# Ordering of the Vector engine's and the Scalar engine's PSUM reads in the delta-rule triangular solve

A Trainium2 kernel in raw Bass, reviewed for correctness before it was run.

## The reference

~~~python
import numpy as np
import jax
import jax.numpy as jnp
def _softmax(x, axis=-1):
    return jax.nn.softmax(x, axis=axis)
def _gelu(x):
    return jax.nn.gelu(x, approximate=True)
def _silu(x):
    return jax.nn.silu(x)
def _sigmoid(x):
    return jax.nn.sigmoid(x)
def _layernorm(x, axis=-1, eps=1e-05):
    m = jnp.mean(x, axis=axis, keepdims=True)
    v = jnp.var(x, axis=axis, keepdims=True)
    return (x - m) / jnp.sqrt(v + eps)
def _scatter_add(tgt, idx, src, axis=0):
    return tgt.at[idx].add(src)
def _segment_sum(src, seg, n):
    return jax.ops.segment_sum(src, seg, n)
kernel_name = 'mk_audio_tower_d1_tok_aud1d512_r4_948a04'
def setup_inputs(seed: int=0):
    np.random.seed(seed)
    _w = jnp.asarray
    def _rec_inputs():
        import jax
        import jax.numpy as jnp
        _rk = jax.random.key(seed)
        x = -0.00238186 + 1.00146 * jax.random.normal(jax.random.fold_in(_rk, 1), (64, 5000), jnp.float32)
        return x
    x = _rec_inputs()
    def _L0_tok_setup():
        import jax, jax.numpy as jnp
        import numpy as np
        B, E, G, P = (8, 16, 5000, 128)
        MASK_DENSITY = 0.1
        key = jax.random.key(seed)
        k_x, k_w, k_m = jax.random.split(key, 3)
        x = jax.random.normal(k_x, (B, G), dtype=jnp.float32)
        weight = jax.random.normal(k_w, (E, G, P), dtype=jnp.float32) * 0.01
        bias = jnp.zeros((E, P), dtype=jnp.float32)
        mask = (jax.random.uniform(k_m, (G, P)) < MASK_DENSITY).astype(jnp.float32)
        return {'x': x, 'weight': weight, 'bias': bias, 'mask': mask}
    _L0_tok_all = _L0_tok_setup()
    _L0_tok_in = {k: v for k, v in _L0_tok_all.items() if k in ('weight', 'bias', 'mask')}
    del _L0_tok_all
    def _L0_attn_setup():
        import jax, jax.numpy as jnp
        import numpy as np
        B, S, IN, HID, H, D, FF = (8, 512, 128, 128, 8, 64, 512)
        EPS = 1e-05
        def layer_norm(x, g, b):
            m = jnp.mean(x, axis=-1, keepdims=True)
            v = jnp.mean(jnp.square(x - m), axis=-1, keepdims=True)
            return (x - m) * jax.lax.rsqrt(v + EPS) * g + b
        def delta_rule(q, k, v, beta):
            def step(W, inp):
                qt, kt, vt, bt = inp
                wk = jnp.einsum('bhde,bhe->bhd', W, kt)
                v_new = bt * (vt - wk)
                W = W + jnp.einsum('bhd,bhe->bhde', v_new, kt)
                out = jnp.einsum('bhde,bhe->bhd', W, qt)
                return (W, out)
            bsz = q.shape[1]
            W0 = jnp.zeros((bsz, H, D, D), dtype=q.dtype)
            _, outs = jax.lax.scan(step, W0, (q, k, v, beta))
            return outs
        def fast_ff(x, ln_g, ln_b, slow_w, out_w):
            slen, bsz, _ = x.shape
            h = layer_norm(x, ln_g, ln_b)
            qkvb = jnp.einsum('sbi,oi->sbo', h, slow_w).reshape(slen, bsz, H, 3 * D + 1)
            q, k, v, beta = jnp.split(qkvb, [D, 2 * D, 3 * D], axis=-1)
            q = jax.nn.softmax(q, axis=-1)
            k = jax.nn.softmax(k, axis=-1)
            beta = jax.nn.sigmoid(beta)
            attn = delta_rule(q, k, v, beta)
            o = jnp.einsum('sbd,od->sbo', attn.reshape(slen, bsz, H * D), out_w)
            return x + o
        def ffn(x, ln_g, ln_b, w1, b1, w2, b2):
            h = layer_norm(x, ln_g, ln_b)
            h = jax.nn.relu(jnp.einsum('sbi,fi->sbf', h, w1) + b1)
            return x + jnp.einsum('sbf,of->sbo', h, w2) + b2
        key = jax.random.key(seed)
        ks = jax.random.split(key, 8)
        s = 0.02
        return {'x': jax.random.normal(ks[0], (B, S, IN), jnp.float32), 'ip_w': s * jax.random.normal(ks[1], (HID, IN), jnp.float32), 'ip_b': jnp.zeros((HID,), jnp.float32), 'fw_ln_g': jnp.ones((2, HID), jnp.float32), 'fw_ln_b': jnp.zeros((2, HID), jnp.float32), 'fw_slow_w': s * jax.random.normal(ks[2], (2, H * (3 * D + 1), HID), jnp.float32), 'fw_out_w': s * jax.random.normal(ks[3], (2, HID, H * D), jnp.float32), 'ff_ln_g': jnp.ones((HID,), jnp.float32), 'ff_ln_b': jnp.zeros((HID,), jnp.float32), 'ff_w1': s * jax.random.normal(ks[4], (FF, HID), jnp.float32), 'ff_b1': jnp.zeros((FF,), jnp.float32), 'ff_w2': s * jax.random.normal(ks[5], (HID, FF), jnp.float32), 'ff_b2': jnp.zeros((HID,), jnp.float32)}
    _L0_attn_all = _L0_attn_setup()
    _L0_attn_in = {k: v for k, v in _L0_attn_all.items() if k in ('ip_w', 'ip_b', 'fw_ln_g', 'fw_ln_b', 'fw_slow_w', 'fw_out_w', 'ff_ln_g', 'ff_ln_b', 'ff_w1', 'ff_b1', 'ff_w2', 'ff_b2')}
    del _L0_attn_all
    def _L0_ffn_setup():
        import jax, jax.numpy as jnp
        import numpy as np
        import math
        D_MODEL = 128
        N_EXPERTS = 128
        TOP_K = 8
        N_HEADS = 8
        D_KEYS = 128
        HALF = D_KEYS // 2
        N_BATCH, T_SEQ = (2, 512)
        key = jax.random.key(seed)
        k1, k2, k3, k4, k5, k6 = jax.random.split(key, 6)
        queries = jax.random.normal(k1, (N_BATCH, T_SEQ, D_MODEL), dtype=jnp.float32)
        bound_q = 1.0 / math.sqrt(D_MODEL)
        Wq = jax.random.uniform(k2, (N_HEADS * D_KEYS, D_MODEL), minval=-bound_q, maxval=bound_q, dtype=jnp.float32)
        bq = jax.random.uniform(k3, (N_HEADS * D_KEYS,), minval=-bound_q, maxval=bound_q, dtype=jnp.float32)
        bound_k = 1.0 / math.sqrt(HALF)
        keys = jax.random.uniform(k4, (N_HEADS, 2, N_EXPERTS, HALF), minval=-bound_k, maxval=bound_k, dtype=jnp.float32)
        std = D_MODEL ** (-0.5)
        w_down_embed = std * jax.random.normal(k5, (N_EXPERTS * N_EXPERTS, D_MODEL), dtype=jnp.float32)
        w_up_embed = std * jax.random.normal(k6, (N_EXPERTS * N_EXPERTS, D_MODEL), dtype=jnp.float32)
        return {'queries': queries, 'Wq': Wq, 'bq': bq, 'keys': keys, 'w_down_embed': w_down_embed, 'w_up_embed': w_up_embed}
    _L0_ffn_all = _L0_ffn_setup()
    _L0_ffn_in = {k: v for k, v in _L0_ffn_all.items() if k in ('Wq', 'bq', 'keys', 'w_down_embed', 'w_up_embed')}
    del _L0_ffn_all
    return {'x': x, 'L0_tok_weight': _L0_tok_in['weight'], 'L0_tok_bias': _L0_tok_in['bias'], 'L0_tok_mask': _L0_tok_in['mask'], 'L0_attn_ip_w': _L0_attn_in['ip_w'], 'L0_attn_ip_b': _L0_attn_in['ip_b'], 'L0_attn_fw_ln_g': _L0_attn_in['fw_ln_g'], 'L0_attn_fw_ln_b': _L0_attn_in['fw_ln_b'], 'L0_attn_fw_slow_w': _L0_attn_in['fw_slow_w'], 'L0_attn_fw_out_w': _L0_attn_in['fw_out_w'], 'L0_attn_ff_ln_g': _L0_attn_in['ff_ln_g'], 'L0_attn_ff_ln_b': _L0_attn_in['ff_ln_b'], 'L0_attn_ff_w1': _L0_attn_in['ff_w1'], 'L0_attn_ff_b1': _L0_attn_in['ff_b1'], 'L0_attn_ff_w2': _L0_attn_in['ff_w2'], 'L0_attn_ff_b2': _L0_attn_in['ff_b2'], 'L0_ffn_Wq': _L0_ffn_in['Wq'], 'L0_ffn_bq': _L0_ffn_in['bq'], 'L0_ffn_keys': _L0_ffn_in['keys'], 'L0_ffn_w_down_embed': _L0_ffn_in['w_down_embed'], 'L0_ffn_w_up_embed': _L0_ffn_in['w_up_embed']}
def reference(x, L0_tok_weight, L0_tok_bias, L0_tok_mask, L0_attn_ip_w, L0_attn_ip_b, L0_attn_fw_ln_g, L0_attn_fw_ln_b, L0_attn_fw_slow_w, L0_attn_fw_out_w, L0_attn_ff_ln_g, L0_attn_ff_ln_b, L0_attn_ff_w1, L0_attn_ff_b1, L0_attn_ff_w2, L0_attn_ff_b2, L0_ffn_Wq, L0_ffn_bq, L0_ffn_keys, L0_ffn_w_down_embed, L0_ffn_w_up_embed):
    import jax
    import jax.numpy as jnp
    def _L0_tok_ref(x, weight, bias, mask):
        import jax, jax.numpy as jnp
        import numpy as np
        B, E, G, P = (8, 16, 5000, 128)
        MASK_DENSITY = 0.1
        W = weight * mask[None, :, :]
        out = jnp.einsum('bg,egp->bep', x, W)
        return out + bias[None, :, :]
    def _L0_attn_ref(x, ip_w, ip_b, fw_ln_g, fw_ln_b, fw_slow_w, fw_out_w, ff_ln_g, ff_ln_b, ff_w1, ff_b1, ff_w2, ff_b2):
        import jax, jax.numpy as jnp
        import numpy as np
        B, S, IN, HID, H, D, FF = (8, 512, 128, 128, 8, 64, 512)
        EPS = 1e-05
        def layer_norm(x, g, b):
            m = jnp.mean(x, axis=-1, keepdims=True)
            v = jnp.mean(jnp.square(x - m), axis=-1, keepdims=True)
            return (x - m) * jax.lax.rsqrt(v + EPS) * g + b
        def delta_rule(q, k, v, beta):
            def step(W, inp):
                qt, kt, vt, bt = inp
                wk = jnp.einsum('bhde,bhe->bhd', W, kt)
                v_new = bt * (vt - wk)
                W = W + jnp.einsum('bhd,bhe->bhde', v_new, kt)
                out = jnp.einsum('bhde,bhe->bhd', W, qt)
                return (W, out)
            bsz = q.shape[1]
            W0 = jnp.zeros((bsz, H, D, D), dtype=q.dtype)
            _, outs = jax.lax.scan(step, W0, (q, k, v, beta))
            return outs
        def fast_ff(x, ln_g, ln_b, slow_w, out_w):
            slen, bsz, _ = x.shape
            h = layer_norm(x, ln_g, ln_b)
            qkvb = jnp.einsum('sbi,oi->sbo', h, slow_w).reshape(slen, bsz, H, 3 * D + 1)
            q, k, v, beta = jnp.split(qkvb, [D, 2 * D, 3 * D], axis=-1)
            q = jax.nn.softmax(q, axis=-1)
            k = jax.nn.softmax(k, axis=-1)
            beta = jax.nn.sigmoid(beta)
            attn = delta_rule(q, k, v, beta)
            o = jnp.einsum('sbd,od->sbo', attn.reshape(slen, bsz, H * D), out_w)
            return x + o
        def ffn(x, ln_g, ln_b, w1, b1, w2, b2):
            h = layer_norm(x, ln_g, ln_b)
            h = jax.nn.relu(jnp.einsum('sbi,fi->sbf', h, w1) + b1)
            return x + jnp.einsum('sbf,of->sbo', h, w2) + b2
        out = jnp.einsum('bsi,hi->bsh', x, ip_w) + ip_b
        out = out.transpose(1, 0, 2)
        out = fast_ff(out, fw_ln_g[0], fw_ln_b[0], fw_slow_w[0], fw_out_w[0])
        out = ffn(out, ff_ln_g, ff_ln_b, ff_w1, ff_b1, ff_w2, ff_b2)
        out = fast_ff(out, fw_ln_g[1], fw_ln_b[1], fw_slow_w[1], fw_out_w[1])
        return out.transpose(1, 0, 2)
    def _L0_ffn_ref(queries, Wq, bq, keys, w_down_embed, w_up_embed):
        import jax, jax.numpy as jnp
        import numpy as np
        import math
        D_MODEL = 128
        N_EXPERTS = 128
        TOP_K = 8
        N_HEADS = 8
        D_KEYS = 128
        HALF = D_KEYS // 2
        N_BATCH, T_SEQ = (2, 512)
        N, T, D = queries.shape
        H, E, K = (N_HEADS, N_EXPERTS, TOP_K)
        q_tok = queries.reshape(-1, D)
        qh = q_tok @ Wq.T + bq
        qh = qh.reshape(-1, H, 2, HALF)
        sub_scores = jnp.einsum('nhcf,hcef->nhce', qh, keys)
        s, idx = jax.lax.top_k(sub_scores, K)
        all_scores = (s[:, :, 0, :, None] + s[:, :, 1, None, :]).reshape(-1, H, K * K)
        all_idx = (idx[:, :, 0, :, None] * E + idx[:, :, 1, None, :]).reshape(-1, H, K * K)
        best_s, best_pos = jax.lax.top_k(all_scores, K)
        indices = jnp.take_along_axis(all_idx, best_pos, axis=-1)
        w_down = w_down_embed[indices]
        w_up = w_up_embed[indices]
        x = jnp.einsum('nd,nhkd->nhk', q_tok, w_down)
        x = jax.nn.gelu(x)
        vals = x * jax.nn.softmax(best_s, axis=-1)
        out = jnp.einsum('nhk,nhkd->nd', vals, w_up)
        return out.reshape(N, T, D)
    h = _L0_tok_ref(x, L0_tok_weight, L0_tok_bias, L0_tok_mask)
    h = h + _L0_attn_ref(_layernorm(h, axis=-1), L0_attn_ip_w, L0_attn_ip_b, L0_attn_fw_ln_g, L0_attn_fw_ln_b, L0_attn_fw_slow_w, L0_attn_fw_out_w, L0_attn_ff_ln_g, L0_attn_ff_ln_b, L0_attn_ff_w1, L0_attn_ff_b1, L0_attn_ff_w2, L0_attn_ff_b2)
    h = h + _L0_ffn_ref(_layernorm(h, axis=-1), L0_ffn_Wq, L0_ffn_bq, L0_ffn_keys, L0_ffn_w_down_embed, L0_ffn_w_up_embed)
    return h
_drawn_inputs = setup_inputs
def setup_inputs(seed=0):
    import zlib
    import numpy as np
    out = dict(_drawn_inputs(seed))
    spreads = {'L0_tok_bias': (0.0, 0.1),
     'L0_attn_ip_b': (0.0, 0.1),
     'L0_attn_fw_ln_g': (1.0, 0.6),
     'L0_attn_fw_ln_b': (0.0, 0.577),
     'L0_attn_ff_ln_g': (1.0, 0.2),
     'L0_attn_ff_ln_b': (0.0, 0.1),
     'L0_attn_ff_b1': (0.0, 0.1),
     'L0_attn_ff_b2': (0.0, 0.1)}
    factors = {}
    for name, (base, spread) in spreads.items():
        noise = np.random.default_rng([zlib.crc32(name.encode()), seed]).standard_normal(out[name].shape)
        drawn = base * np.exp(spread * noise) if base else spread * noise
        out[name] = jnp.asarray(drawn.astype(out[name].dtype))
    for name, factor in factors.items():
        out[name] = (out[name] * factor).astype(out[name].dtype)
    return out
~~~

## The kernel before

This version failed with a data race:

~~~text
PsumBankConflict: PSUM bank conflict (core 0): DVE READ(ps) and the earlier Activation READ(ps) both use PSUM bank 4, partitions 0-31, and nothing orders them: the earlier instruction is Activation instruction #36 and engine DVE is only synchronized with Activation instructions through #35. Two engines may not access one 2048-byte PSUM bank within the same 32-partition quadrant at the same time, reads included and whether or not their bytes overlap (here partitions 0-127 on Activation and 0-127 on DVE): the bank is one single-ported RAM per partition and the hardware does not arbitrate. On trn2 the NEFF runs to completion and NRT reports TRAINIUM_NC_ERROR_TYPE_PSUM_COLLISION (NRT_EXEC_COMPLETED_WITH_ERR, code 1004), a colliding read can return corrupted data and a colliding Activation or DVE write is mostly dropped; measured for every pairing of a PE write, an Activation read or write and a DVE read or write in one block, clean across quadrants and across banks. Order the two with a semaphore wait, or put them on different banks. (neuron-cc's scheduler fences such pairs, in a pass concourse does not run; Tile serializes the accesses to each PSUM bank.)
Prior Instruction I-582 : ACT Activation wait:S[product0]>=1 out=[dt.float32@u_raw0_set:[[512, 128], [1, 512]]] in=[dt.float32@ps_set+2048:[[4096, 128], [1, 512]], 0, 1, 0] func=ActivationFunctionType.Copy  update:S[moved_c0]++1
[cut]
~~~

~~~python
from contextlib import ExitStack
import numpy as np
import concourse.bass as bass
from concourse import mybir
F32 = mybir.dt.float32
U32 = mybir.dt.uint32
I32 = mybir.dt.int32
ALU = mybir.AluOpType
ACT = mybir.ActivationFunctionType
AX = mybir.AxisListType
B, G = 64, 5000
S, P = 16, 128
H, D = 8, 64
HP = H // 2
FC = 4
K = 8
SLOTS = H * K
TILES = B * S // P
GP = 125
GC = G // GP
CG = 4
WG = GC // CG
RING = 4
EPS = 1e-5
QKV = 3 * H * D + H
OFF = {}
_at = 0
for _name, _n in (("ip", P), ("slow0", QKV), ("slow1", QKV), ("out0", HP * P), ("out1", HP * P),
                  ("w1", FC * P), ("w2", FC * P), ("wq", H * P), ("keys", H * P),
                  ("g0", 1), ("b0", 1), ("g1", 1), ("b1", 1), ("gf", 1), ("bf", 1), ("fb1", FC), ("bq", H)):
    OFF[_name] = _at
    _at += _n
PACKED = _at
(P_U, P_L, P_S, P_A2, P_T4, P_T4T, P_A4, P_T8T, P_Y, P_W, P_Z) = range(1, 12)
PRODUCTS = 11
(V_T2T, V_U8, V_T2, V_S, V_A2, V_A4, V_R) = range(1, 8)
MOVED_V = 7
(C_U, C_T4, C_T4T, C_T8T, C_Y, C_Z) = range(1, 7)
MOVED_C = 6
NORMS = 5
CHUNKS = 4
CS = SLOTS // CHUNKS
def build(nc, weight, x_t, mask, packed, bias, rows, fconst, iconst, table, h_dram, out):
    with ExitStack() as ctx:
        def sb(name, shape, dt=F32):
            return ctx.enter_context(nc.sbuf_tensor(name, shape, dt))
        def sem(name):
            return ctx.enter_context(nc.semaphore(name))
        mats = sb("mats", [P, PACKED])
        bias_sb = sb("bias_sb", [P, P])
        rows_sb = sb("rows_sb", [P, 2 * P])
        fc_sb = sb("fc_sb", [P, 3 * P + K])
        ic_sb = sb("ic_sb", [P, 4 * P], I32)
        mask_mem = sb("mask_mem", [P, GC * P])
        x_mem = sb("x_mem", [P, GC * B])
        mask_sb, x_sb = mask_mem[0:GP, :], x_mem[0:GP, :]
        ring = sb("ring", [P, RING, S // 2 * CG * P])
        rows_got = ring[:, :, :].rearrange("p r (s n) -> p (r s) n", n=2 * P)
        h_cols = sb("h_cols", [P, 2, 512])
        h_tok = sb("h_tok", [P, TILES, P])
        ident = fc_sb[:, 0:P]
        mask_u8 = fc_sb[:, P:2 * P]
        mask_s = fc_sb[:, 2 * P:3 * P]
        iota8 = fc_sb[:, 3 * P:3 * P + K]
        m1, m1t, m2, m4 = (ic_sb[:, P * n:P * (n + 1)] for n in range(4))
        def mat(name, n, w=P):
            return mats[:, OFF[name] + n * w:OFF[name] + (n + 1) * w]
        stats = sb("stats", [P, 6])
        mv = sb("mv", [P, 2])
        var = sb("var", [P, 1])
        rs = sb("rs", [P, 1])
        rs2 = sb("rs2", [P, 1])
        normed = sb("normed", [P, P])
        normed_t = sb("normed_t", [P, P])
        h0 = sb("h0", [P, P])
        xs = sb("xs", [P, P])
        xs2 = sb("xs2", [P, P])
        ff = x_mem[:, (H + HP) * P:(H + HP + FC) * P].rearrange("p (n q) -> p n q", n=FC)
        nmax = sb("nmax", [P, 2 * H])
        esum = sb("esum", [P, 2 * H])
        rsum = sb("rsum", [P, 2 * H])
        tb = sb("tb", [P, H])
        beta = sb("beta", [P, H])
        rb = sb("rb", [P, H])
        rrb = sb("rrb", [P, H])
        eqk = sb("eqk", [P, 2 * H, D])
        ekc = sb("ekc", [P, H, D])
        rhs_v = sb("rhs_v", [P, H, D])
        eq_t = sb("eq_t", [P, HP, P])
        ek_t = sb("ek_t", [P, HP, P])
        ekc_t = sb("ekc_t", [P, HP, P])
        def halves(name, width=P):
            return [sb(f"{name}{f}", [P, HP, width]) for f in range(2)]
        u_raw, u8, s_m = halves("u_raw"), halves("u8"), halves("s_m")
        t2, t2t, a2, a4 = halves("t2_"), halves("t2t_"), halves("a2_"), halves("a4_")
        t4, t4t, t8t = halves("t4_"), halves("t4t_"), halves("t8t_")
        y, r2, z = halves("y", D), halves("r2_", D), halves("z", D)
        o_t = x_mem[:, H * P:H * P + HP * P].rearrange("p (i q) -> p i q", i=HP)
        qh_t = x_mem[:, 0:H * P].rearrange("p (h q) -> p h q", h=H)
        best = sb("best", [P, 2, H, K])
        besti = sb("besti", [P, 2, H, K], U32)
        bestf = sb("bestf", [P, 2, H, K])
        top = sb("top", [P, H, K])
        topi = sb("topi", [P, H, K], U32)
        pos = sb("pos", [P, 2, SLOTS], U32)
        posf = sb("posf", [P, 2, SLOTS])
        half_i = sb("half_i", [P, 2, SLOTS])
        shifted = sb("shifted", [P, H, K])
        w_exp = sb("w_exp", [P, H, K])
        w_sum = sb("w_sum", [P, H])
        w_rec = sb("w_rec", [P, H])
        w_next = sb("w_next", [P, SLOTS])
        idx_next = sb("idx_next", [P, SLOTS], U32)
        w_now = sb("w_now", [P, SLOTS])
        idx_now = sb("idx_now", [P, SLOTS], U32)
        q_now = sb("q_now", [P, P])
        h_now = sb("h_now", [P, P])
        prod = mask_mem[:, 0:CS * P].rearrange("p (s q) -> p s q", s=CS)
        xd = sb("xd", [P, CS])
        g1, g2 = sb("g1_", [P, CS]), sb("g2_", [P, CS])
        g3, g4 = sb("g3_", [P, CS]), sb("g4_", [P, CS])
        th = sb("th", [P, CS])
        val = sb("val", [P, CS])
        diag = mask_mem[:, CS * P:2 * CS * P].rearrange("p (s q) -> p s q", s=CS)
        cand = mask_mem[:, 2 * CS * P:2 * CS * P + H * K * K].rearrange("p (h a b) -> p h a b", h=H, a=K)
        hot = mask_mem[:, 2 * CS * P + H * K * K:2 * CS * P + 2 * H * K * K].rearrange("p (s a) -> p s a", a=K)
        ps = ctx.enter_context(nc.psum_tensor("ps", [P, 8 * 512], F32))
        def bank(n, lo=0, hi=512):
            return ps[:, 512 * n + lo:512 * n + hi]
        SOLVE = ((4, 5, 6), (0, 1, 3))
        UP = 7
        w_landed = [sem(f"w_landed{n}") for n in range(RING)]
        x_landed, mask_landed, mats_landed = sem("x_landed"), sem("mask_landed"), sem("mats_landed")
        consts_landed = sem("consts_landed")
        masked, w_used, h_summed, h_copied = sem("masked"), sem("w_used"), sem("h_summed"), sem("h_copied")
        h_stored, h_loaded = sem("h_stored"), sem("h_loaded")
        v_done = sem("v_done")
        c_done = sem("c_done")
        setup_done = sem("setup_done")
        norm_ready, norm_turned, norm_moved = sem("norm_ready"), sem("norm_turned"), sem("norm_moved")
        proj_ready = sem("proj_ready")
        qk_ready, v_ready, nmax_ready = sem("qk_ready"), sem("v_ready"), sem("nmax_ready")
        tb_ready, e_ready, eq_ready, ekc_ready = sem("tb_ready"), sem("e_ready"), sem("eq_ready"), sem("ekc_ready")
        ek_turned, eq_turned, ekc_turned = sem("ek_turned"), sem("eq_turned"), sem("ekc_turned")
        ek_moved, eq_moved, ekc_moved = sem("ek_moved"), sem("eq_moved"), sem("ekc_moved")
        product = [sem(f"product{f}") for f in range(2)]
        moved_v = [sem(f"moved_v{f}") for f in range(2)]
        moved_c = [sem(f"moved_c{f}") for f in range(2)]
        rhs_ready = sem("rhs_ready")
        o_ready, o_moved, att_ready = sem("o_ready"), sem("o_moved"), sem("att_ready")
        ff1_ready, ff1_moved, ff2_ready = sem("ff1_ready"), sem("ff1_moved"), sem("ff2_ready")
        qh_ready, qh_moved, scores_ready = sem("qh_ready"), sem("qh_moved"), sem("scores_ready")
        top_shifted, top_exped, idx_ready = sem("top_shifted"), sem("top_exped"), sem("idx_ready")
        got = [sem(f"got{n}") for n in range(CHUNKS)]
        u_ready, th_ready, val_ready, diag_ready, up_done = (sem("u_ready"), sem("th_ready"), sem("val_ready"),
                                                             sem("diag_ready"), sem("up_done"))
        out_ready, out_stored = sem("out_ready"), sem("out_stored")
        def at(t, a_tile, n):
            return t * a_tile + n
        def al(t, l, a_layer, n):
            return t * (2 * a_layer) + (l * a_layer + n)
        block = ctx.enter_context(nc.Block())
        @block.sync
        def _(sp):
            sp.dma_start(x_sb[:, :], x_t).then_inc(x_landed, 16)
            w_view = weight.rearrange("e (p c) q -> p e (c q)", p=GP)
            for n in range(2 * WG):
                grp, half = n // 2, n % 2
                if n == 1:
                    sp.dma_start(mask_sb[:, :], mask.rearrange("(p c) q -> p (c q)", p=GP)).then_inc(mask_landed, 16)
                if n >= RING:
                    sp.wait_ge(w_used, n - RING + 1)
                sp.dma_start(ring[0:GP, n % RING, :].rearrange("p (e k) -> p e k", e=S // 2),
                             w_view[:, S // 2 * half:S // 2 * (half + 1), CG * P * grp:CG * P * (grp + 1)]
                             ).then_inc(w_landed[n % RING], 16)
            h_view = h_dram.rearrange("b (f j i) q -> j b f (i q)", f=2, j=2)
            sp.wait_ge(h_copied, 2)
            for j in range(2):
                sp.dma_start(h_view[j], h_cols[B * j:B * (j + 1), :, :]).then_inc(h_stored, 16)
            sp.wait_ge(h_stored, 32)
            sp.dma_start(h_tok[:, :, :], h_dram.rearrange("(t a) e q -> (a e) t q", t=TILES)).then_inc(h_loaded, 16)
            out_view = out.rearrange("(t a) e q -> t (a e) q", t=TILES)
            with sp.Fori(0, TILES) as t:
                sp.wait_ge(out_ready, t + 1)
                sp.dma_start(out_view[bass.ds(t, 1), :, :].rearrange("t p q -> p (t q)"),
                             h_tok[:, bass.ds(t, 1), :].rearrange("p t q -> p (t q)")).then_inc(out_stored, 16)
            sp.wait_ge(out_stored, 16 * TILES)
        @block.gpsimd
        def _(pool):
            def gather(t, first):
                pool.wait_ge(idx_ready, t + 1)
                for c in range(CHUNKS):
                    if not first:
                        pool.wait_ge(up_done, at(t, CHUNKS, c + 1 - CHUNKS))
                    pool.nop(nofuse=True)
                    for s in range(CS * c, CS * (c + 1)):
                        pool.indirect_dma_start(
                            out=rows_got[:, s, :], out_offset=None, in_=table,
                            in_offset=bass.IndirectOffsetOnAxis(ap=idx_now[:, s:s + 1], axis=0)
                        ).then_inc(got[c], 16)
            gather(0, True)
            with pool.Fori(1, TILES) as t:
                gather(t, False)
        @block.scalar
        def _(act):
            act.dma_start(fc_sb[:, :], fconst).then_inc(consts_landed, 16)
            act.dma_start(ic_sb[:, :], iconst).then_inc(consts_landed, 16)
            for n in range(P // S):
                act.dma_start(bias_sb[S * n:S * (n + 1), :], bias).then_inc(consts_landed, 16)
            act.dma_start(rows_sb[:, :], rows.partition_broadcast(P)).then_inc(consts_landed, 16)
            act.dma_start(mats[:, :], packed).then_inc(mats_landed, 16)
            act.wait_ge(consts_landed, 16 * (3 + P // S))
            act.wait_ge(mats_landed, 16)
            for f in range(2):
                act.wait_ge(h_summed, f + 1)
                nc.scalar.activation(h_cols[:, f, :], bank(f), ACT.Copy).then_inc(h_copied, 1)
            def move_norm(t, n, g=None, b=None):
                act.wait_ge(norm_turned, at(t, NORMS, n + 1))
                if g is None:
                    nc.scalar.activation(normed_t[:, :], bank(6, 0, P), ACT.Copy).then_inc(norm_moved, 1)
                else:
                    nc.scalar.activation(normed_t[:, :], bank(6, 0, P), ACT.Identity,
                                         bias=mat(b, 0, 1), scale=mat(g, 0, 1)).then_inc(norm_moved, 1)
            def layer_start(t, l):
                act.wait_ge(v_ready, al(t, l, 1, 1))
                nc.scalar.activation(tb[:, :], bank(3, 0, H), ACT.Tanh, scale=0.5).then_inc(tb_ready, 1)
                act.wait_ge(nmax_ready, al(t, l, 1, 1))
                for j in (*range(H, 2 * H), *range(H)):
                    nc.scalar.activation(eqk[:, j, :], ps[:, D * j:D * (j + 1)], ACT.Exp, bias=nmax[:, j:j + 1],
                                         accum_out=esum[:, j:j + 1]).then_inc(e_ready, 1)
                act.wait_ge(ek_turned, al(t, l, 1, 1))
                nc.scalar.activation(ek_t[:, :, :], bank(1), ACT.Copy).then_inc(ek_moved, 1)
                act.wait_ge(eq_turned, al(t, l, 1, 1))
                nc.scalar.activation(eq_t[:, :, :], bank(0), ACT.Copy).then_inc(eq_moved, 1)
            def layer_solve(t, l):
                def move(f, p, dst, src):
                    act.wait_ge(product[f], al(t, l, PRODUCTS, p))
                    nc.scalar.activation(dst[f][:, :, :], src, ACT.Copy).then_inc(moved_c[f], 1)
                for f in range(2):
                    move(f, P_U, u_raw, bank(SOLVE[f][0]))
                for f in range(2):
                    move(f, P_T4, t4, bank(SOLVE[f][0]))
                    move(f, P_T4T, t4t, bank(SOLVE[f][1]))
                for f in range(2):
                    move(f, P_T8T, t8t, bank(SOLVE[f][1]))
                for f in range(2):
                    move(f, P_Y, y, bank(SOLVE[f][0], 0, HP * D))
                for f in range(2):
                    move(f, P_Z, z, bank(SOLVE[f][0], 0, HP * D))
            def feed_forward(t):
                act.wait_ge(ff1_ready, t + 1)
                for n in range(FC):
                    nc.scalar.activation(ff[:, n, :], bank(0, P * n, P * (n + 1)), ACT.Relu,
                                         bias=mat("fb1", n, 1)).then_inc(ff1_moved, 1)
            def routing(t):
                act.wait_ge(qh_ready, t + 1)
                for h in range(H):
                    nc.scalar.activation(qh_t[:, h, :], ps[:, 4 * 512 + P * h:4 * 512 + P * (h + 1)], ACT.Identity,
                                         bias=mat("bq", h, 1)).then_inc(qh_moved, 1)
                act.wait_ge(top_shifted, t + 1)
                nc.scalar.activation(w_exp[:, :, :], shifted[:, :, :], ACT.Exp).then_inc(top_exped, 1)
            def combine(t, c):
                act.wait_ge(u_ready, at(t, CHUNKS, c + 1))
                nc.scalar.activation(th[:, :], g3[:, :], ACT.Tanh, scale=0.7978845608028654).then_inc(th_ready, 1)
                act.wait_ge(val_ready, at(t, CHUNKS, c + 1))
                if c >= 1:
                    act.wait_ge(up_done, at(t, CHUNKS, c))
                for k in range(CS):
                    last = nc.scalar.activation(diag[:, k, :], ident, ACT.Copy, scale=val[:, k:k + 1])
                last.then_inc(diag_ready, 1)
            def attend(t, chunk):
                move_norm(t, 0)
                move_norm(t, 1, "g0", "b0")
                layer_start(t, 0)
                chunk(0)
                layer_solve(t, 0)
                chunk(1)
                move_norm(t, 2, "gf", "bf")
                feed_forward(t)
                move_norm(t, 3, "g1", "b1")
                layer_start(t, 1)
                chunk(2)
                layer_solve(t, 1)
                move_norm(t, 4)
                routing(t)
                chunk(3)
            attend(0, lambda c: None)
            with act.Fori(1, TILES) as t:
                attend(t, lambda c: combine(t - 1, c))
            for c in range(CHUNKS):
                combine(TILES - 1, c)
        @block.vector
        def _(dve):
            v = nc.vector
            count = {v_done: 0, c_done: 0}
            a_tile = {v_done: 0, c_done: 0}
            def did(instruction, s=v_done):
                count[s] += 1
                return instruction.then_inc(s, 1)
            def settle(t, s=v_done, alone=False):
                dve.wait_ge(s, at(t, a_tile[s], count[s]))
                if alone:
                    dve.nop(nofuse=True)
            def hold():
                dve.nop(nofuse=True)
            dve.wait_ge(consts_landed, 16 * (3 + P // S))
            for dst in (*t2, *t2t, *a2, *a4):
                v.tensor_copy(dst[:, :, :], ident.unsqueeze(1).broadcast_to([P, HP, P])).then_inc(setup_done, 1)
            dve.wait_ge(mask_landed, 16)
            for n in range(2 * WG):
                grp = n // 2
                w = ring[0:GP, n % RING, :].rearrange("p (e k) -> p e k", e=S // 2)
                m = mask_sb[:, CG * P * grp:CG * P * (grp + 1)]
                dve.wait_ge(w_landed[n % RING], 16 * (n // RING + 1))
                v.tensor_tensor(w, w, m.unsqueeze(1).broadcast_to([GP, S // 2, CG * P]), ALU.mult).then_inc(masked, 1)
            dve.wait_ge(setup_done, 8)
            dve.wait_ge(h_loaded, 16)
            dve.wait_ge(mats_landed, 16)
            def layer_norm(t, src):
                did(v.bn_stats(stats[:, :], src))
                settle(t, alone=True)
                did(v.bn_aggr(mv[:, :], stats[:, :]))
                settle(t)
                did(v.tensor_scalar(var[:, :], mv[:, 1:2], EPS, None, ALU.add))
                settle(t)
                did(v.tensor_scalar(rs2[:, :].bitcast(I32), var[:, :].bitcast(I32), 1, None, ALU.arith_shift_right))
                settle(t)
                did(v.tensor_scalar(rs[:, :].bitcast(I32), rs2[:, :].bitcast(I32), -1.0, float(0x5F3759DF),
                                    ALU.mult, ALU.add))
                settle(t)
                for _ in range(4):
                    did(v.scalar_tensor_tensor(rs2[:, :], rs[:, :], var[:, :], rs[:, :], ALU.mult, ALU.mult))
                    settle(t)
                    did(v.tensor_scalar(rs2[:, :], rs2[:, :], -0.5, 1.5, ALU.mult, ALU.add))
                    settle(t)
                    did(v.tensor_tensor(rs[:, :], rs[:, :], rs2[:, :], ALU.mult))
                    settle(t)
                v.tensor_scalar(normed[:, :], src, mv[:, 0:1], rs[:, :], ALU.subtract, ALU.mult).then_inc(norm_ready, 1)
            def layer_start(t, l):
                dve.wait_ge(qk_ready, al(t, l, 1, 1))
                v.tensor_reduce(nmax[:, :], ps[:, 0:2 * H * D].rearrange("p (j d) -> p j d", d=D), AX.X, ALU.max,
                                negate=True).then_inc(nmax_ready, 1)
                dve.wait_ge(tb_ready, al(t, l, 1, 1))
                did(v.tensor_scalar(beta[:, :], tb[:, :], 0.5, 0.5, ALU.mult, ALU.add))
                dve.wait_ge(e_ready, al(t, l, 2 * H, H))
                did(v.reciprocal(rsum[:, H:2 * H], esum[:, H:2 * H]))
                settle(t)
                did(v.tensor_tensor(rb[:, :], beta[:, :], rsum[:, H:2 * H], ALU.mult))
                settle(t)
                did(v.scalar_tensor_tensor(rrb[:, :], rb[:, :], -1.0, rsum[:, H:2 * H], ALU.mult, ALU.mult))
                settle(t)
                v.tensor_tensor(ekc[:, :, :], eqk[:, H:2 * H, :], rrb[:, :].unsqueeze(2).broadcast_to([P, H, D]),
                                    ALU.mult).then_inc(ekc_ready, 1)
                dve.wait_ge(e_ready, al(t, l, 2 * H, 2 * H))
                did(v.reciprocal(rsum[:, 0:H], esum[:, 0:H]))
                settle(t)
                v.tensor_tensor(eqk[:, 0:H, :], eqk[:, 0:H, :], rsum[:, 0:H].unsqueeze(2).broadcast_to([P, H, D]),
                                    ALU.mult).then_inc(eq_ready, 1)
                dve.wait_ge(v_ready, al(t, l, 1, 1))
                v.tensor_tensor(rhs_v[:, :, :], bank(2).rearrange("p (h d) -> p h d", d=D),
                                    rb[:, :].unsqueeze(2).broadcast_to([P, H, D]), ALU.mult).then_inc(rhs_ready, 1)
                dve.wait_ge(ekc_turned, al(t, l, 1, 1))
                v.tensor_copy(ekc_t[:, :, :], bank(3)).then_inc(ekc_moved, 1)
            def layer_solve(t, l):
                def masks(m):
                    return m.unsqueeze(1).broadcast_to([P, HP, P])
                def four(f, n):
                    return bank(SOLVE[f][n]).rearrange("p (i q) -> p i q", i=HP)
                def ready(f, p):
                    dve.wait_ge(product[f], al(t, l, PRODUCTS, p))
                for f in range(2):
                    ready(f, P_U)
                    hold()
                    v.copy_predicated(t2t[f][:, :, :], masks(m1t), four(f, 0)).then_inc(moved_v[f], 1)
                    v.tensor_tensor(u8[f][:, :, :], four(f, 0), masks(mask_u8), ALU.mult).then_inc(moved_v[f], 1)
                for f in range(2):
                    ready(f, P_L)
                    hold()
                    v.copy_predicated(t2[f][:, :, :], masks(m1), four(f, 1)).then_inc(moved_v[f], 1)
                for f in range(2):
                    ready(f, P_S)
                    v.tensor_tensor(s_m[f][:, :, :], four(f, 2), masks(mask_s), ALU.mult).then_inc(moved_v[f], 1)
                for f in range(2):
                    ready(f, P_A2)
                    hold()
                    v.copy_predicated(a2[f][:, :, :], masks(m2), four(f, 1)).then_inc(moved_v[f], 1)
                for f in range(2):
                    ready(f, P_A4)
                    hold()
                    v.copy_predicated(a4[f][:, :, :], masks(m4), four(f, 0)).then_inc(moved_v[f], 1)
                for f in range(2):
                    ready(f, P_W)
                    v.tensor_tensor(r2[f][:, :, :], bank(SOLVE[f][1], 0, HP * D).rearrange("p (i d) -> p i d", d=D),
                                        rhs_v[:, :, :].rearrange("p (i f) d -> p f i d", f=2)[:, f],
                                        ALU.add).then_inc(moved_v[f], 1)
                dve.wait_ge(o_ready, al(t, l, 1, 1))
                v.tensor_copy(o_t[:, :, :], bank(6)).then_inc(o_moved, 1)
                dve.wait_ge(att_ready, al(t, l, 1, 1))
            def routing(t):
                dve.wait_ge(scores_ready, t + 1)
                hold()
                for c in range(2):
                    for h in range(H):
                        did(v.max(best[:, c, h, :], ps[:, P * (H * c + h):P * (H * c + h + 1)]))
                settle(t, alone=True)
                for c in range(2):
                    for h in range(H):
                        did(v.max_index(besti[:, c, h, :], best[:, c, h, :], ps[:, P * (H * c + h):P * (H * c + h + 1)]))
                did(v.tensor_tensor(cand[:, :, :, :], best[:, 0, :, :].unsqueeze(3).broadcast_to([P, H, K, K]),
                                    best[:, 1, :, :].unsqueeze(2).broadcast_to([P, H, K, K]), ALU.add))
                settle(t)
                did(v.tensor_copy(bestf[:, :, :, :], besti[:, :, :, :]))
                for h in range(H):
                    did(v.max(top[:, h, :], cand[:, h, :, :]))
                settle(t)
                v.tensor_tensor(shifted[:, :, :], top[:, :, :], top[:, :, 0:1].broadcast_to([P, H, K]),
                                    ALU.subtract).then_inc(top_shifted, 1)
                for h in range(H):
                    did(v.max_index(topi[:, h, :], top[:, h, :], cand[:, h, :, :].rearrange("p a b -> p (a b)")))
                settle(t)
                flat = topi[:, :, :].rearrange("p h k -> p (h k)")
                did(v.tensor_scalar(pos[:, 0, :], flat, 3, None, ALU.logical_shift_right))
                did(v.tensor_scalar(pos[:, 1, :], flat, 7, None, ALU.bitwise_and))
                settle(t)
                did(v.tensor_copy(posf[:, :, :], pos[:, :, :]))
                settle(t)
                for c in range(2):
                    did(v.tensor_tensor(hot[:, :, :], posf[:, c, :].unsqueeze(2).broadcast_to([P, SLOTS, K]),
                                        iota8.unsqueeze(1).broadcast_to([P, SLOTS, K]), ALU.is_equal))
                    settle(t)
                    hot4 = hot[:, :, :].rearrange("p (h k) a -> p h k a", h=H)
                    did(v.tensor_tensor(hot4, hot4, bestf[:, c, :, :].unsqueeze(2).broadcast_to([P, H, K, K]), ALU.mult))
                    settle(t)
                    did(v.tensor_reduce(half_i[:, c, :], hot[:, :, :], AX.X, ALU.add))
                    settle(t)
                did(v.scalar_tensor_tensor(idx_next[:, :], half_i[:, 0, :], float(P), half_i[:, 1, :], ALU.mult, ALU.add))
                dve.wait_ge(top_exped, t + 1)
                did(v.tensor_reduce(w_sum[:, :], w_exp[:, :, :], AX.X, ALU.add))
                settle(t)
                did(v.reciprocal(w_rec[:, :], w_sum[:, :]))
                settle(t)
                did(v.scalar_tensor_tensor(w_next[:, :].rearrange("p (h k) -> p h k", h=H), w_exp[:, :, :], 0.5,
                                           w_rec[:, :].unsqueeze(2).broadcast_to([P, H, K]), ALU.mult, ALU.mult))
                settle(t)
            def combine(t, c):
                did(v.tensor_tensor(prod[:, :, :], rows_got[:, CS * c:CS * (c + 1), 0:P],
                                    q_now[:, :].unsqueeze(1).broadcast_to([P, CS, P]), ALU.mult), c_done)
                settle(t, c_done)
                did(v.tensor_reduce(xd[:, :], prod[:, :, :], AX.X, ALU.add), c_done)
                settle(t, c_done)
                did(v.tensor_tensor(g1[:, :], xd[:, :], xd[:, :], ALU.mult), c_done)
                settle(t, c_done)
                did(v.tensor_scalar(g2[:, :], g1[:, :], 0.044715, 1.0, ALU.mult, ALU.add), c_done)
                settle(t, c_done)
                v.tensor_tensor(g3[:, :], g2[:, :], xd[:, :], ALU.mult).then_inc(u_ready, 1)
                dve.wait_ge(th_ready, at(t, CHUNKS, c + 1))
                did(v.scalar_tensor_tensor(g4[:, :], th[:, :], 1.0, xd[:, :], ALU.add, ALU.mult), c_done)
                settle(t, c_done)
                v.tensor_tensor(val[:, :], g4[:, :], w_now[:, CS * c:CS * (c + 1)], ALU.mult).then_inc(val_ready, 1)
            def landed(t, c):
                dve.wait_ge(got[c], at(t, 16 * CS, 16 * CS))
            def finish(t, tile):
                dve.wait_ge(up_done, at(t, CHUNKS, CHUNKS))
                v.tensor_tensor(tile, bank(UP, 0, P), h_now[:, :], ALU.add).then_inc(out_ready, 1)
            def hand_over_indices(t):
                v.tensor_copy(idx_now[:, :], idx_next[:, :]).then_inc(idx_ready, 1)
            def hand_over_rest(t):
                did(v.tensor_copy(w_now[:, :], w_next[:, :]))
                did(v.tensor_copy(q_now[:, :], normed[:, :]))
                did(v.tensor_copy(h_now[:, :], h0[:, :]))
                settle(t)
            def attend(t, h_tile, chunk):
                did(v.tensor_tensor(h0[:, :], h_tile, bias_sb[:, :], ALU.add))
                settle(t)
                layer_norm(t, h0[:, :])
                dve.wait_ge(proj_ready, t + 1)
                did(v.tensor_tensor(xs[:, :], bank(5, 0, P), rows_sb[:, 0:P], ALU.add))
                settle(t)
                layer_norm(t, xs[:, :])
                layer_start(t, 0)
                chunk(0)
                layer_solve(t, 0)
                did(v.tensor_tensor(xs[:, :], xs[:, :], bank(5, 0, P), ALU.add))
                settle(t)
                layer_norm(t, xs[:, :])
                did(v.tensor_tensor(xs2[:, :], xs[:, :], rows_sb[:, P:2 * P], ALU.add))
                settle(t)
                chunk(1)
                dve.wait_ge(ff2_ready, t + 1)
                did(v.tensor_tensor(xs[:, :], xs2[:, :], bank(5, 0, P), ALU.add))
                settle(t)
                layer_norm(t, xs[:, :])
                layer_start(t, 1)
                did(v.tensor_tensor(xs2[:, :], xs[:, :], h0[:, :], ALU.add))
                settle(t)
                chunk(2)
                layer_solve(t, 1)
                did(v.tensor_tensor(h0[:, :], xs2[:, :], bank(5, 0, P), ALU.add))
                settle(t)
                layer_norm(t, h0[:, :])
                routing(t)
            attend(0, h_tok[:, 0, :], lambda c: None)
            hand_over_indices(0)
            hand_over_rest(0)
            a_tile[v_done] = count[v_done]
            a_tile[c_done] = 5 * CHUNKS
            with dve.Fori(1, TILES) as t:
                count[v_done] = count[c_done] = 0
                def chunk(c):
                    landed(t - 1, c)
                    combine(t - 1, c)
                attend(t, h_tok[:, bass.ds(t, 1), :].rearrange("p t q -> p (t q)"), chunk)
                landed(t - 1, CHUNKS - 1)
                hand_over_indices(t)
                combine(t - 1, CHUNKS - 1)
                finish(t - 1, h_tok[:, bass.ds(t - 1, 1), :].rearrange("p t q -> p (t q)"))
                hand_over_rest(t)
            assert count[v_done] == a_tile[v_done] and count[c_done] == a_tile[c_done]
            count[c_done] = 0
            for c in range(CHUNKS):
                landed(TILES - 1, c)
                combine(TILES - 1, c)
            finish(TILES - 1, h_tok[:, TILES - 1, :])
        @block.tensor
        def _(pe):
            pe.wait_ge(x_landed, 16)
            for n in range(2 * WG):
                grp, half = n // 2, n % 2
                pe.wait_ge(masked, n + 1)
                w = ring[0:GP, n % RING, :].rearrange("p (e c q) -> p e c q", e=S // 2, c=CG)
                for k in range(CG):
                    c = CG * grp + k
                    for j in range(2):
                        last = nc.tensor.matmul(
                            bank(half)[B * j:B * (j + 1), :].rearrange("p (e q) -> p e q", e=S // 4),
                            x_sb[:, B * c:B * (c + 1)], w[:, S // 4 * j:S // 4 * (j + 1), k, :],
                            start=(c == 0), stop=(c == GC - 1))
                last.then_inc(w_used, 1)
                if grp == WG - 1:
                    pe.nop(nofuse=True)
                    nc.tensor.drain().then_inc(h_summed, 1)
            pe.wait_ge(mats_landed, 16)
            pe.wait_ge(consts_landed, 16 * (3 + P // S))
            mm = nc.tensor.matmul
            def turn_norm(t, n):
                pe.wait_ge(norm_ready, at(t, NORMS, n + 1))
                nc.tensor.transpose(bank(6, 0, P), normed[:, :], ident).then_inc(norm_turned, 1)
            def norm_t_ready(t, n):
                pe.wait_ge(norm_moved, at(t, NORMS, n + 1))
            def layer_start(t, l):
                w = f"slow{l}"
                norm_t_ready(t, 1 + 2 * l)
                for n in range(2):
                    last = mm(bank(n), normed_t[:, :], mat(w, n, H * D), start=True, stop=True)
                last.then_inc(qk_ready, 1)
                mm(bank(2), normed_t[:, :], mat(w, 2, H * D), start=True, stop=True)
                mm(bank(3, 0, H), normed_t[:, :], mats[:, OFF[w] + 3 * H * D:OFF[w] + QKV],
                   start=True, stop=True).then_inc(v_ready, 1)
                pairs = eqk[:, :, :].rearrange("p (i f) d -> p i (f d)", f=2)
                pe.wait_ge(e_ready, al(t, l, 2 * H, H))
                for i in range(HP):
                    last = nc.tensor.transpose(bank(1, P * i, P * (i + 1)), pairs[:, HP + i, :], ident)
                last.then_inc(ek_turned, 1)
                pe.wait_ge(tb_ready, al(t, l, 1, 1))
                pe.wait_ge(ekc_ready, al(t, l, 1, 1))
                for i in range(HP):
                    last = nc.tensor.transpose(bank(3, P * i, P * (i + 1)),
                                               ekc[:, :, :].rearrange("p (i f) d -> p i (f d)", f=2)[:, i, :], ident)
                last.then_inc(ekc_turned, 1)
                pe.wait_ge(eq_ready, al(t, l, 1, 1))
                for i in range(HP):
                    last = nc.tensor.transpose(bank(0, P * i, P * (i + 1)), pairs[:, i, :], ident)
                last.then_inc(eq_turned, 1)
            def layer_solve(t, l):
                def col(f, n, i, w=P):
                    return bank(SOLVE[f][n], w * i, w * (i + 1))
                def scores(n, lhs, rhs):
                    for i in range(HP):
                        for f in range(2):
                            last = mm(col(f, n, i), lhs[D * f:D * (f + 1), i, :], rhs[D * f:D * (f + 1), i, :],
                                      start=True, stop=True)
                            if i == HP - 1:
                                last.then_inc(product[f], 1)
                def multiply(f, n, lhs, rhs, w=P):
                    for i in range(HP):
                        last = mm(col(f, n, i, w), lhs[:, i, :], rhs[:, i, :], start=True, stop=True)
                    last.then_inc(product[f], 1)
                def by_vector(f, n):
                    pe.wait_ge(moved_v[f], al(t, l, MOVED_V, n))
                def by_scalar(f, n):
                    pe.wait_ge(moved_c[f], al(t, l, MOVED_C, n))
                pe.wait_ge(ek_moved, al(t, l, 1, 1))
                pe.wait_ge(ekc_moved, al(t, l, 1, 1))
                pe.wait_ge(eq_moved, al(t, l, 1, 1))
                scores(0, ek_t, ekc_t)
                scores(1, ekc_t, ek_t)
                scores(2, ek_t, eq_t)
                for f in range(2):
                    by_scalar(f, C_U)
                    by_vector(f, V_T2)
                    multiply(f, 1, u_raw[f], t2[f])
                for f in range(2):
                    by_vector(f, V_A2)
                    multiply(f, 0, t2t[f], a2[f])
                    multiply(f, 1, a2[f], t2t[f])
                for f in range(2):
                    by_scalar(f, C_T4T)
                    multiply(f, 0, u_raw[f], t4[f])
                for f in range(2):
                    by_vector(f, V_A4)
                    multiply(f, 1, a4[f], t4t[f])
                pe.wait_ge(rhs_ready, al(t, l, 1, 1))
                rhs = rhs_v[:, :, :].rearrange("p (i f) d -> p f i d", f=2)
                for f in range(2):
                    by_scalar(f, C_T8T)
                    multiply(f, 0, t8t[f], rhs[:, f], D)
                for f in range(2):
                    by_scalar(f, C_Y)
                    multiply(f, 1, u8[f], y[f], D)
                for f in range(2):
                    by_vector(f, V_R)
                    multiply(f, 0, t8t[f], r2[f], D)
                for f in range(2):
                    by_scalar(f, C_Z)
                    pe.nop(nofuse=True)
                    for i in range(HP):
                        last = mm(bank(6)[D * f:D * (f + 1), P * i:P * (i + 1)], z[f][:, i, :], s_m[f][:, i, :],
                                  start=True, stop=True)
                last.then_inc(o_ready, 1)
                pe.wait_ge(o_moved, al(t, l, 1, 1))
                for i in range(HP):
                    last = mm(bank(5, 0, P), o_t[:, i, :], mat(f"out{l}", i), start=(i == 0), stop=(i == HP - 1))
                last.then_inc(att_ready, 1)
            def feed_forward(t):
                norm_t_ready(t, 2)
                for n in range(FC):
                    last = mm(bank(0, P * n, P * (n + 1)), mat("w1", n), normed_t[:, :], start=True, stop=True)
                last.then_inc(ff1_ready, 1)
                for n in range(FC):
                    pe.wait_ge(ff1_moved, at(t, FC, n + 1))
                    last = mm(bank(5, 0, P), ff[:, n, :], mat("w2", n), start=(n == 0), stop=(n == FC - 1))
                last.then_inc(ff2_ready, 1)
            def routing(t):
                norm_t_ready(t, 4)
                for h in range(H):
                    last = mm(ps[:, 4 * 512 + P * h:4 * 512 + P * (h + 1)], mat("wq", h), normed_t[:, :],
                              start=True, stop=True)
                last.then_inc(qh_ready, 1)
                pe.wait_ge(qh_moved, at(t, H, H))
                for h in range(H):
                    for c in range(2):
                        last = mm(ps[:, P * (H * c + h):P * (H * c + h + 1)], qh_t[D * c:D * (c + 1), h, :],
                                  mat("keys", h)[D * c:D * (c + 1), :], start=True, stop=True)
                last.then_inc(scores_ready, 1)
            def combine(t, c):
                pe.wait_ge(diag_ready, at(t, CHUNKS, c + 1))
                for k in range(CS):
                    s = CS * c + k
                    last = mm(bank(UP, 0, P), diag[:, k, :], rows_got[:, s, P:2 * P],
                              start=(s == 0), stop=(s == SLOTS - 1))
                last.then_inc(up_done, 1)
            def attend(t, chunk):
                turn_norm(t, 0)
                norm_t_ready(t, 0)
                mm(bank(5, 0, P), normed_t[:, :], mat("ip", 0), start=True, stop=True).then_inc(proj_ready, 1)
                turn_norm(t, 1)
                layer_start(t, 0)
                chunk(0)
                layer_solve(t, 0)
                chunk(1)
                turn_norm(t, 2)
                feed_forward(t)
                turn_norm(t, 3)
                layer_start(t, 1)
                chunk(2)
                layer_solve(t, 1)
                turn_norm(t, 4)
                routing(t)
                chunk(3)
            attend(0, lambda c: None)
            with pe.Fori(1, TILES) as t:
                attend(t, lambda c: combine(t - 1, c))
            for c in range(CHUNKS):
                combine(TILES - 1, c)
def constants():
    i = np.arange(P)
    row, col = i[:, None], i[None, :]
    same = row // S == col // S
    def off_diagonal(n):
        return (row // (2 * n) == col // (2 * n)) & (row // n % 2 == 1) & (col // n % 2 == 0)
    f = np.concatenate([np.eye(P), off_diagonal(8).T, same & (row <= col), np.tile(np.arange(K), (P, 1))], axis=1)
    m = np.concatenate([off_diagonal(1), off_diagonal(1).T, off_diagonal(2), off_diagonal(4)], axis=1)
    return f.astype(np.float32), m.astype(np.int32)
def kernel(x, L0_tok_weight, L0_tok_bias, L0_tok_mask, L0_attn_ip_w, L0_attn_ip_b, L0_attn_fw_ln_g, L0_attn_fw_ln_b,
           L0_attn_fw_slow_w, L0_attn_fw_out_w, L0_attn_ff_ln_g, L0_attn_ff_ln_b, L0_attn_ff_w1, L0_attn_ff_b1,
           L0_attn_ff_w2, L0_attn_ff_b2, L0_ffn_Wq, L0_ffn_bq, L0_ffn_keys, L0_ffn_w_down_embed, L0_ffn_w_up_embed):
    import concourse.bacc as bacc
    from concourse.bass_utils import run_bass_kernel_spmd
    def slow(w):
        w = np.asarray(w).reshape(H, 3 * D + 1, P)
        parts = [w[:, D * n:D * (n + 1)].reshape(H * D, P) for n in range(3)] + [w[:, 3 * D]]
        return np.concatenate(parts, axis=0).T
    def chunked(w):
        w = np.asarray(w)
        return w.reshape(w.shape[0], -1, P).transpose(2, 1, 0).reshape(P, -1)
    def column(v):
        return np.asarray(v).reshape(-1, P).T
    packed = np.concatenate([
        np.asarray(L0_attn_ip_w).T, slow(L0_attn_fw_slow_w[0]), slow(L0_attn_fw_slow_w[1]),
        chunked(L0_attn_fw_out_w[0]), chunked(L0_attn_fw_out_w[1]),
        np.asarray(L0_attn_ff_w1).T, chunked(L0_attn_ff_w2), np.asarray(L0_ffn_Wq).T,
        np.asarray(L0_ffn_keys).transpose(1, 3, 0, 2).reshape(P, H * P),
        column(L0_attn_fw_ln_g[0]), column(L0_attn_fw_ln_b[0]), column(L0_attn_fw_ln_g[1]), column(L0_attn_fw_ln_b[1]),
        column(L0_attn_ff_ln_g), column(L0_attn_ff_ln_b), column(L0_attn_ff_b1), column(L0_ffn_bq)], axis=1)
    assert packed.shape == (P, PACKED)
    fconst, iconst = constants()
    arrays = {
        "weight": np.asarray(L0_tok_weight),
        "x_t": np.asarray(x).T.reshape(GP, GC * B),
        "mask": np.asarray(L0_tok_mask),
        "packed": packed,
        "bias": np.asarray(L0_tok_bias),
        "rows": np.concatenate([np.asarray(L0_attn_ip_b), np.asarray(L0_attn_ff_b2)]),
        "fconst": fconst,
        "iconst": iconst,
        "table": np.concatenate([np.asarray(L0_ffn_w_down_embed), np.asarray(L0_ffn_w_up_embed)], axis=1),
    }
    nc = bacc.Bacc("TRN2", target_bir_lowering=False, num_devices=1)
    arrays = {k: np.ascontiguousarray(a) for k, a in arrays.items()}
    args = [nc.dram_tensor(k, a.shape, mybir.dt.from_np(a.dtype), kind="ExternalInput").ap() for k, a in arrays.items()]
    h_dram = nc.dram_tensor("h_dram", (B, S, P), F32, kind="Internal").ap()
    out = nc.dram_tensor("out", (B, S, P), F32, kind="ExternalOutput").ap()
    build(nc, *args, h_dram, out)
    r = run_bass_kernel_spmd(nc, [arrays], core_ids=[0])
    return r.results[0]["out"]
~~~

## The change

The solve keeps two sets of heads in flight, each with its own PSUM banks, and both the Scalar engine and the Vector engine evacuate the first product U. The change makes the Vector engine start its reads of U only once the Scalar engine has finished copying U to `u_raw`. It does so with the existing `moved_c` semaphores, so no new semaphore or bank is needed. The Vector engine reaches the matmul that wrote U through the Scalar engine's own wait on it.

~~~diff
--- before.py
+++ after.py
@@ -368,9 +368,9 @@
                     return bank(SOLVE[f][n]).rearrange("p (i q) -> p i q", i=HP)
                 def ready(f, p):
                     dve.wait_ge(product[f], al(t, l, PRODUCTS, p))
                 for f in range(2):
-                    ready(f, P_U)
+                    dve.wait_ge(moved_c[f], al(t, l, MOVED_C, C_U))
                     hold()
                     v.copy_predicated(t2t[f][:, :, :], masks(m1t), four(f, 0)).then_inc(moved_v[f], 1)
                     v.tensor_tensor(u8[f][:, :, :], four(f, 0), masks(mask_u8), ALU.mult).then_inc(moved_v[f], 1)
                 for f in range(2):
~~~

## The check

The check is the build for the chip, then a run in the instruction-level simulator with its race detector on. The run must end, and the outputs must be finite and agree with the reference within bounds. The ways it can end:

A. it passes
B. a data race: two accesses to the same memory (SBUF, PSUM or DRAM) that nothing orders, a PSUM bank conflict among them
C. a semaphore race: a wait that different increments can meet, or an increment or clear that is not ordered with a wait and can change what the wait sees
D. deadlock or hang: instructions wait on each other for ever, whether the build finds the cycle, the simulator stops, or the run times out
E. NaN or inf turns up in an output or on the way
F. wrong values: finite, but they differ from the reference by more than the check allows
G. a read of memory that was never written or still holds another tile's data, or an access out of bounds
H. the build refuses the kernel: no space, an operand or instruction that the hardware rules do not allow, or a check of the builder such as low-precision accumulation
I. the chip stops the program with an error

## The review, before the run

**The changed wait.** `SOLVE = ((4, 5, 6), (0, 1, 3))`, so U lies in bank 4 for f=0 and bank 0 for f=1. ACT runs `move(f, P_U, u_raw, ...)` after `product[f]` and increments `moved_c[f]`. DVE now waits `moved_c[f] >= al(t, l, MOVED_C, C_U)`, which is 12t + 6l + 1.

ACT makes six increments per layer and f, in the order U, T4, T4T, T8T, Y, Z, so that value is met by the U copy and nothing else. ACT's copy waits only on PE, so the new wait closes no cycle. PE write to DVE read is now ordered through ACT. The detector already accepted such a chain: the `ek` transposes overwrite bank 1, which DVE reduced, behind ACT's `e_ready`.

**Remaining bank sharing in the solve.** The earlier run stopped here, so everything later is untested.
- n0 (4/0): PE's T4 waits `V_A2` = 5, which covers T2T = 1 and U8 = 2. A4 waits `C_T4T`, so ACT's T4 read is over. Y follows the `V_A4` wait, and Z follows `C_Y`.
- n1 (5/1): A2 waits `V_T2`, T4T waits `V_A2`, T8T follows `C_T4T`, and W follows `C_T8T`. DVE's r2 read therefore comes after ACT's T8T read.
- n2 (6/3): only DVE reads it. PE reuses bank 6 for o after `V_S`, and `o_moved` guards the next transposes into it.
- Product order 1–11 and `moved_v` order 1–7 match the order of issue on each engine.

**Other banks.**
- `nmax_ready` orders DVE's reduce of banks 0–1 before ACT's exps.
- `tb_ready` frees bank 3 before the `ekc` transposes.
- Bank 2 is read by DVE alone.
- `qh_moved` frees banks 4–5 before the next projection.
- Bank 7 restarts only behind `diag_ready`, which follows `finish` of the preceding tile.

**Loop counts.** `got[c]` rises by 16·16 = 256 per tile, and the wait is for the whole group. `up_done` is 4 per tile; the gather's 4t + c − 3 is chunk c of the preceding tile. `c_done` is 5 per chunk and 20 per tile. The assertion checks that `v_done` counts agree between tile 0 and the loop body. Chunk placement is consistent on DVE, ACT and PE.

**Buffers in flight.** `idx_now` is rewritten after all four `landed` waits. `rows_got` is refilled after `up_done`. `diag` is rewritten after `up_done` for c ≥ 1, and for c = 0 through DVE's `finish`. `val` is rewritten after the next `th_ready`, which follows ACT's earlier reads of it. `prod`, `diag`, `cand` and `hot` fill exactly 5120 columns without overlap.

**Algebra.** z = T8(r + L8·T8·r), with T2, T4 and T8 built from identity-initialised tiles, matches the inverse of the 16-step unit lower triangle. The factor −beta/esum² and `rb` absorb the key normalisation. A tile holds eight full sequences, so no state crosses tiles. GELU, the softmax half factor, index decoding and residuals agree with the reference. `setup_done` covers the identity fills, and all PSUM columns that are read have been written.

**Least trusted places.** In `hand_over_rest`, `h_now` is overwritten three DVE instructions after `finish` reads it, with no wait between. This is a write after a read on one in-order engine, and the engine reads first. A near tie at rank 8 or 9 could also swap a selected expert, with a small effect on a single token.

Chances: A 83%, B 7%, C 1%, D 2%, E 1%, F 4%, G 1%, H 1%, I 0%.

Forecast: A.

## The result

The version failed with a data race.

~~~text
RaceCondition: Single-core race (core 0)
WRITE(h_now) without proper synchronization with prior op READ(h_now) which is DVE instruction #484, but this WRITE is only synchronized with DVE instructions through #483.
Prior Instruction I-2268 : DVE TensorTensor out=[dt.float32@h_tok_set:R[DVE_tmp_2273][[1024, 128], [1, 128]]] in=[dt.float32@ps_set+3584:[[4096, 128], [1, 128]], dt.float32@h_now_set:[[128, 128], [1, 128]]] op=AluOpType.add  update:S[out_ready]++1
Current Instruction I-2277 : DVE TensorCopy out=[dt.float32@h_now_set:[[128, 128], [1, 128]]] in=[dt.float32@h0_set:[[128, 128], [1, 128]]]  update:S[v_done]++1
~~~

## The repair

A later version passed the same check. Against the failing version:

~~~diff
--- before.py
+++ after.py
@@ -514,6 +514,7 @@
                 hand_over_indices(t)
                 combine(t - 1, CHUNKS - 1)
                 finish(t - 1, h_tok[:, bass.ds(t - 1, 1), :].rearrange("p t q -> p (t q)"))
+                dve.wait_ge(out_ready, t)
                 hand_over_rest(t)
             assert count[v_done] == a_tile[v_done] and count[c_done] == a_tile[c_done]
             count[c_done] = 0
~~~

## Why

**The fault.** `finish` ends a tile with

`v.tensor_tensor(tile, bank(UP, 0, P), h_now[:, :], ALU.add).then_inc(out_ready, 1)`

so it reads `h_now` and signals only `out_ready`. `hand_over_rest(t)` follows at once. It issues three copies, the last being `did(v.tensor_copy(h_now[:, :], h0[:, :]))`. The Vector engine waits on nothing between `finish` and that copy. The `settle(t)` in `hand_over_rest` stands after the copies, and it waits on `v_done`, which `finish` never raises. This is a write after a read with no completion wait, both on one engine.

**The numbers.** The message's numbers fall out if DVE instructions are counted from 1, leaving out waits and nops.
- Setup has 8 identity copies and 20 mask multiplies, 28 in all.
- One `attend` has 5 norms of 18, 7 residual adds, 2 layer starts of 10, 2 solves of 15, and 64 in `routing`, 211 in all.
- The hand-overs of tile 0 add 4, so 28 + 211 + 4 = 243 precede the loop.
- The first trip, t = 1, adds 211, three chunks of 7, one index copy and a fourth chunk of 7, which is 240.

The `val` multiply of the last chunk is therefore #483, and `finish` is #484, the instruction named as the READ.

**Why "through #483".** `finish` waits for `up_done` to reach 4 in this trip. That increment follows PE's wait on `diag_ready`, ACT's wait on `val_ready`, and so the `val` multiply, #483. The chain makes DVE ordered with its own work up to #483. Nothing returns the completion of #484 to DVE. The register-held `h_tok` offset in the message also fits the loop's `finish`, since the last one writes the fixed `h_tok[:, TILES - 1, :]`.

**The change under review.** `dve.wait_ge(moved_c[f], al(t, l, MOVED_C, C_U))` has nothing to do with this race. The earlier bank conflict was not reported again and the run got into the first loop trip. The passing version keeps the line. The `h_now` lines were already there in the version before, whose run stopped earlier.

**The repair.** It adds `dve.wait_ge(out_ready, t)` between `finish` and `hand_over_rest(t)`. Only `finish` raises `out_ready`. On trip t it has run for tiles 0 to t − 1, so the value is exactly t once the current one is complete. The copy into `h_now` then cannot begin before that read is over.

This is a real ordering, not a way to quiet the check, and the version with it passed. The hand-over before the loop needs no such wait, because no `finish` has run yet. `w_now` was already safe through the `up_done` chain, and `q_now` through `settle(t, c_done)`.

**Not settled.** The log names the first trip only. The same code runs in the later trips, but no run shows them failing. Nor is it shown whether the values would have been wrong without the wait.

## On a chip

Nothing shown establishes harm on a chip. The Trainium skill's "VectorE: DVE Perf Modes" measures stale data for a same-engine read after a write, where one intervening Vector instruction removed it; it gives no case of a write after a read between two instructions, and here two copies stand between the read and the write. Harm looks unlikely but is unproven, so what is certain is the checker's objection.

## The review in hindsight

The review found the exact pair and then excused it: "This is a write after a read on one in-order engine, and the engine reads first." It named the cause but left B at 7% and forecast A. The step assumed that order of issue counts as synchronization for the race detector, which no line shown supports.

The code argued against it. In `routing`, the `settle(t)` after `did(v.tensor_reduce(half_i[:, c, :], hot[:, :, :], AX.X, ALU.add))` on the first pass guards only the next write of `hot`, as `half_i` is not read until both passes are over. That is a same-engine write after a read, and the kernel waits there.

The earlier tool message also stated synchronization as "through" a numbered instruction. Asking that question at the `h_now` copy gives the answer: the `up_done` chain reaches the `val` multiply and stops one instruction short of `finish`. The review's closing of the U conflict and its bank table agree with the later pass.

## What to carry to other kernels

In hand-synchronized code, check write-after-read pairs on one engine as strictly as pairs across engines: the race detector here wanted the reader's completion to come back through a semaphore. For each buffer that is overwritten, find every compute instruction that reads the old contents, the semaphore that it or a later compute instruction of its engine raises, and a wait before the write that its completion reaches, directly or through other engines, or, for a pair on one engine, an explicit drain. An instruction that signals a different semaphore from its neighbours, as `finish` does with `out_ready`, may not be covered by the usual settling wait. When a change clears the first reported fault, read the code that the earlier run never reached as untested.
